# Three-layer relational graph convolution with residual and final layer normalization

A Trainium2 kernel in raw Bass, and a series of changes to it. Each change is traced through the code, then its result is given.

The kernel runs three layers of a relational graph convolution over 6250 nodes and 106250 edges, then adds the input and normalizes each row. The GpSimd queue gathers source rows into `ring`; the vector engine builds weighted one-hot matrices from edge keys; the tensor engine multiplies the two into `ps_a`, the scalar engine copies the sums out, and the tensor engine applies the relation weights into `ps_o`, which the vector engine adds into `out_t`. At a layer's end `send_blocks` transposes `out_t` in 13 blocks of up to 512 nodes through six PSUM banks, `ps_r`, `ps_a` and `ps_o`. The vector and scalar engines empty these banks into `rows`, from which the sync engine stores to `table` or `out`. Semaphores order the engines, many of them used as credits: `take` waits for one credit and removes it, and each block passes through `block_full` and `block_free`.

## The inputs

The reference program's inputs, by name, type and shape:

~~~text
x: float32 [6250, 128]
src: int32 [106250]
dst: int32 [106250]
edge_type_8: int32 [106250]
L0_gnn_Ws: float32 [3, 8, 128, 128]
L0_gnn_W_roots: float32 [3, 128, 128]
L0_gnn_bs: float32 [3, 128]
~~~

## The kernel

This version passes the check below. Parts that the changes do not touch are left out, as marked.

~~~python
from contextlib import ExitStack
import concourse.bass as bass
from concourse import mybir
F32 = mybir.dt.float32
BF16 = mybir.dt.bfloat16
I32 = mybir.dt.int32
ALU = mybir.AluOpType
ACT = mybir.ActivationFunctionType
AX = mybir.AxisListType
N = 6250
E = 106250
D = 128
R = 8
L = 3
P = 128
EPS = 1e-5
RAW = -(-E // (P * P))
FULL = E // (P * P)
TAIL = (E - FULL * P * P) // P
REST = E - FULL * P * P - TAIL * P
CT = 16
GT = 4
G = 26
LOOKS = [0, 4, 8, 13, 17, 21, 26]
AHEAD = G // 2
PAIR = 2 * GT
NU = -(-E // (P * CT))
UNITS = 4
NU += -NU % UNITS
NT = NU * CT
assert NT % (G * GT) == 0
NL = NT // (G * GT)
WIN = 16
KEYS = R * WIN
BN = 8
CELLS = BN * R
BUCKETS = -(-N // BN)
NEAR = WIN // BN + 1
BWIN = 32
PARTS = 3
NO_TYPE = 2000
BLK = 512
NB = -(-N // BLK)
NS = -(-N // P)
TB = BLK // P
BANKS = 6
PER = NU // UNITS // NB
NTAIL = N - (NS - 1) * P
NPAD = N + WIN
BPAD = BUCKETS + BWIN
def rgcn(nc, x, src, dst, typ, Ws, Wr, bs, out, table):
    with ExitStack() as ctx:
        def sb(name, shape, dt):
            return ctx.enter_context(nc.sbuf_tensor(name, shape, dt))
        def sem(name):
            return ctx.enter_context(nc.semaphore(name))
        def pair(name):
            return [sem(f"{name}{i}") for i in range(2)]
# ... lines 59 to 103 left out
        with ExitStack() as early:
            def sb_early(name, shape, dt):
                return early.enter_context(nc.sbuf_tensor(name, shape, dt))
# ... lines 107 to 128 left out
        ps_a = [ctx.enter_context(nc.psum_tensor(f"ps_a{i}", [P, BLK], F32)) for i in range(2)]
        ps_o = [ctx.enter_context(nc.psum_tensor(f"ps_o{i}", [P, BLK], F32)) for i in range(2)]
        ps_r = [ctx.enter_context(nc.psum_tensor(f"ps_r{i}", [P, BLK], F32)) for i in range(2)]
        ps_c = ps_a + ps_o
        ps_w = [ctx.enter_context(nc.psum_tensor(f"ps_w{i}", [P, BLK], F32)) for i in range(2)]
# ... lines 134 to 171 left out
        sums_ready = [sem(f"sums_ready_{e}") for e in ("pe", "act")]
        rows_full = pair("rows_full")
        table_ready = sem("table_ready")
        idx_full = [sem(f"idx_full{q}") for q in range(G)]
        gathered = [sem(f"gathered{q}") for q in range(G)]
        block_full = [sem(f"block_full{i}") for i in range(BANKS)]
        block_free = [sem(f"block_free{i}") for i in range(BANKS)]
        oh_full = pair("oh_full")
        oh_free = pair("oh_free")
        a_full = pair("a_full")
        a_free = sem("a_free")
        sums_full = pair("sums_full")
        sums_free = pair("sums_free")
        added = sem("added")
        o_full = pair("o_full")
        o_free = pair("o_free")
        r_full_act = pair("r_full_act")
        r_full_dve = pair("r_full_dve")
        r_free = pair("r_free")
        h_free = sem("h_free")
        stats_in = sem("stats_in")
        var_ready = sem("var_ready")
        std_ready = sem("std_ready")
        rstd_ready = sem("rstd_ready")
        shift_ready = sem("shift_ready")
        out_full = sem("out_full")
        def take(eng, credit):
            eng.wait_ge(credit, 1)
            eng.sem_inc(credit, -1)
        def load_value(eng, ap, lo, hi, why):
            _, v = nc.values_load_multi_w_load_instructions(
                ap, engines=[eng.engine], min_val=lo, max_val=hi, skip_runtime_bounds_check_because=why)
            return v
        def load_passes(eng):
            return load_value(eng, passes[0:1, 0:1], 1, BUCKETS + 1, "a span of nodes over the window")[0]
        def load_bases(eng, start, n):
            return load_value(eng, base_k[0:1, bass.ds(start, n)], 0, N, "the chip clamps them to N")
        def load_buckets(eng, start, n):
            return load_value(eng, bucket_k[0:1, bass.ds(start, n)], 0, BUCKETS,
                              "the chip clamps them to the number of buckets")
        def block_cols(n):
            return min(BLK, N - n * BLK)
        def tile_rows(n):
            return min(P, N - n * P)
        def blocks_of(n):
            return range(n * TB, min((n + 1) * TB, NS))
        banks = ps_r + ps_a + ps_o
        block = ctx.enter_context(nc.Block())
        @block.sync
        def _(sp):
            cut = FULL * P * P
            sp.wait_ge(raw_cleared, 3)
            for raw, flat, landed in ((raw_dst, dst, dst_in), (raw_src, src, src_in), (raw_typ, typ, typ_in)):
                sp.dma_start(raw[:, 0:FULL, :], flat[0:cut].rearrange("(b p e) -> p b e", p=P, e=P))\
                  .then_inc(landed, 16)
                sp.dma_start(raw[0:TAIL, FULL, :],
                             flat[cut:cut + TAIL * P].rearrange("(p e) -> p e", e=P))\
                  .then_inc(landed, 16)
                sp.dma_start(raw[TAIL:TAIL + 1, FULL, 0:REST],
                             flat[E - REST:E].rearrange("(p e) -> p e", p=1)).then_inc(landed, 16)
                if raw is raw_dst:
                    sp.dma_start(raw[TAIL:TAIL + 1, FULL, REST:P],
                                 flat[E - (P - REST):E].rearrange("(p e) -> p e", p=1)).then_inc(landed, 16)
                    for tile in range(TAIL + 1, NT - FULL * P):
                        sp.dma_start(raw[tile:tile + 1, FULL, :],
                                     flat[E - P:E].rearrange("(p e) -> p e", p=1)).then_inc(landed, 16)
            whole = (NS - 1) * P
            sp.dma_start(x_rows[:, 0:NS - 1, :], x[0:whole, :].rearrange("(t p) d -> p t d", p=P))\
              .then_inc(x_in, 16)
            sp.dma_start(x_rows[0:NTAIL, NS - 1, :], x[whole:N, :]).then_inc(x_in, 16)
            def load_weights(layer, landed):
                sp.dma_start(w_rel[:, :, :], Ws[bass.ds(layer, 1), :, :, :].rearrange("l r k d -> k (l r) d"))\
                  .then_inc(w_in, 16)
                sp.dma_start(w_root[:, :], Wr[bass.ds(layer, 1), :, :].rearrange("l k d -> (l k) d"))\
                  .then_inc(w_in, 16)
                sp.dma_start(bias[:, :], bs[bass.ds(layer, 1), :].rearrange("l d -> d l"))\
                  .then_inc(w_in, 16)
                sp.wait_ge(w_in, landed)
                sp.sem_inc(w_ready, 1)
            load_weights(0, 48)
            with sp.Fori(1, L) as layer:
                for n in range(NB):
                    take(sp, rows_full[n % 2])
                    lo, cols = n * BLK, block_cols(n)
                    if cols == BLK:
                        sp.dma_start(table[lo:lo + BLK, :].rearrange("(t p) d -> p t d", p=P),
                                     rows[:, n * TB:(n + 1) * TB, :]).then_inc(table_in, 16)
                    else:
                        sp.dma_start(table[lo:N, :], rows[0:cols, n * TB, :]).then_inc(table_in, 16)
                sp.wait_ge(table_in, layer * (16 * NB))
                sp.sem_inc(table_ready, 1)
                take(sp, w_used)
                load_weights(layer, layer * 48 + 48)
            take(sp, h_free)
            sp.dma_start(x_again[:, 0:NS - 1, :], x[0:whole, :].rearrange("(t p) d -> p t d", p=P))\
              .then_inc(x_in, 16)
            sp.dma_start(x_again[0:NTAIL, NS - 1, :], x[whole:N, :]).then_inc(x_in, 16)
            for n in range(NB):
                take(sp, out_full)
                sp.sem_inc(block_free[n % BANKS], 1)
                lo, cols = n * BLK, block_cols(n)
                if cols == BLK:
                    sp.dma_start(out[lo:lo + BLK, :].rearrange("(t p) d -> p t d", p=P),
                                 rows[:, n * TB:(n + 1) * TB, :]).then_inc(out_in, 16)
                else:
                    sp.dma_start(out[lo:N, :], rows[0:cols, n * TB, :]).then_inc(out_in, 16)
            sp.wait_ge(out_in, 16 * NB)
        @block.gpsimd
        def _(pool):
            nc.gpsimd.memset(raw_typ[:, FULL, :], NO_TYPE).then_inc(raw_cleared, 1)
            nc.gpsimd.memset(raw_dst[:, FULL, :], 0).then_inc(raw_cleared, 1)
            nc.gpsimd.memset(raw_src[:, FULL, :], 0).then_inc(raw_cleared, 1)
            nc.gpsimd.memset(ident[:, :], 0.0).then_inc(const_step, 1)
            nc.gpsimd.memset(eps[:, :], EPS).then_inc(const_ready, 1)
            nc.gpsimd.memset(zeros[:, :], 0.0)
            nc.gpsimd.memset(ones[:, :], 1.0)
            nc.gpsimd.memset(inverse[:, :], 0.0)
            nc.gpsimd.memset(count_k[:, :], 0)
            nc.gpsimd.iota(iota_i[:, :], pattern=[[1, P]], base=0, channel_multiplier=0).then_inc(const_ready, 1)
            pool.wait_ge(const_step, 1)
            nc.gpsimd.affine_select(out=ident[:, :], in_=ident[:, :], compare_op=ALU.not_equal, fill=1.0,
                                    base=0, pattern=[[-1, P]], channel_multiplier=1).then_inc(const_ready, 1)
            def gather_ring(source):
                for q in range(G):
                    take(pool, idx_full[q])
                    for t in range(GT):
                        nc.gpsimd.indirect_dma_start(
                            out=ring[:, q, t, :], out_offset=None, in_=source,
                            in_offset=bass.IndirectOffsetOnAxis(ap=idx[:, q, t:t + 1], axis=0))\
                          .then_inc(gathered[q], 16)
            gather_ring(x)
            take(pool, passes_ready[2])
            count_of = load_passes(pool)
            more = load_value(pool, passes[0:1, 2:3], NL - 1, (BUCKETS + 1) * NL, "NL or more, less one")[0]
            with pool.Fori(0, more):
                gather_ring(x)
            with pool.Fori(1, L):
                take(pool, table_ready)
                with pool.Fori(0, count_of):
                    with pool.Fori(0, NL):
                        gather_ring(table)
        @block.vector
        def _(dve):
            def done(ins):
                ins.then_inc(dve_step, 1)
                dve.wait_ge(dve_step, 1)
                dve.sem_inc(dve_step, -1)
# ... lines 319 to 377 left out
            def cells(start, q):
                b = q % 2
                take(dve, cell_free[b])
                nc.vector.tensor_tensor(
                    oh_cell[:, b, :, :],
                    cell_t[:, bass.ds(start + q * GT, GT)].unsqueeze(1).broadcast_to([P, CELLS, GT]),
                    iota_bf[:, :, 0:GT], ALU.is_equal).then_inc(cell_full[b], 1)
            def load_units(entry, n):
                return load_value(dve, count_k[0:1, bass.ds(entry, n)], 0, BUCKETS,
                                  "the chip clamps them to the number of buckets")
            def add_counts(start, h):
                take(dve, unit_free[h])
                take(dve, counted)
                here = inverse[:, bass.ds(start, BWIN)]
                nc.vector.tensor_tensor(here, here, ps_c[h][0:CELLS, 0:BWIN], ALU.add).then_inc(counted, 1)
            take(dve, bkt_rows_ready)
            for b in range(2):
# ... lines 395 to 398 left out
            def first_windows():
                nc.vector.tensor_copy(base_k[:, :], base_0[:, :])
                nc.vector.tensor_copy(bucket_k[:, :], bucket_0[:, :])
                nc.vector.tensor_copy(brel_k[:, :], brel_t[:, 0:NT + AHEAD * GT])
                done(nc.vector.tensor_copy(rel_k[:, :], rel_t[:, 0:NT]))
            dve.sem_inc(counted, 1)
            with dve.Fori(0, counts_of):
                for h in range(UNITS):
                    nc.vector.memset(ps_c[h][0:CELLS, 0:BWIN], 0.0)
                done(nc.vector.tensor_copy(crel_bf[:, :], crel_k[:, :]))
                for h in range(UNITS):
                    dve.sem_inc(unit_free[h], 1)
                with dve.Fori(0, NU // UNITS) as it:
                    start = load_units(it * UNITS, UNITS)
                    for h in range(UNITS):
                        unit = it * UNITS + h
                        add_counts(start[h], h)
                        nc.vector.tensor_tensor(
                            count_bkt[:, h, :, :],
                            crel_bf[:, bass.ds(unit * CT, CT)].unsqueeze(1).broadcast_to([P, BWIN, CT]),
                            iota_bf[:, 0:BWIN, :], ALU.is_equal)
                        nc.vector.tensor_tensor(
                            count_cell[:, h, :, :],
                            cell_t[:, bass.ds(unit * CT, CT)].unsqueeze(1).broadcast_to([P, CELLS, CT]),
                            iota_bf[:, :, :], ALU.is_equal).then_inc(unit_full[h], 1)
                start = load_units(NU, UNITS)
                for h in range(UNITS):
                    add_counts(start[h], h)
                nc.vector.tensor_scalar(count_k[:, :], count_k[:, :], float(BWIN), float(BUCKETS),
                                        ALU.add, ALU.min)
                done(nc.vector.tensor_scalar(crel_k[:, :], crel_k[:, :], float(BWIN), None, ALU.subtract))
            dve.wait_ge(counted, 1)
            done(nc.vector.tensor_scalar(inverse[:, :], inverse[:, :], 1.0, None, ALU.max))
            done(nc.vector.reciprocal(inverse[:, :], inverse[:, :]))
            done(nc.vector.tensor_copy(inv_parts[:, :, 0], inverse[:, :]))
            done(nc.vector.tensor_tensor(inv_rest[:, :], inverse[:, :], inv_parts[:, :, 0], ALU.subtract))
            done(nc.vector.tensor_copy(inv_parts[:, :, 1], inv_rest[:, :]))
            done(nc.vector.tensor_tensor(inv_parts[:, :, 2], inv_rest[:, :], inv_parts[:, :, 1], ALU.subtract))
            def next_windows():
                nc.vector.tensor_scalar(base_k[:, :], base_k[:, :], float(WIN), float(N), ALU.add, ALU.min)
                nc.vector.tensor_scalar(bucket_k[:, :], bucket_k[:, :], float(WIN // BN), float(BUCKETS), ALU.add, ALU.min)
                nc.vector.tensor_scalar(brel_k[:, :], brel_k[:, :], float(WIN // BN), None, ALU.subtract)
                done(nc.vector.tensor_scalar(rel_k[:, :], rel_k[:, :], float(WIN), None, ALU.subtract))
            def which_bucket(start, tiles):
                nc.vector.tensor_tensor(
                    oh_bkt[:, 0:tiles, :],
                    brel_k[:, bass.ds(start, tiles)].unsqueeze(2).broadcast_to([P, tiles, NEAR]),
                    iota_bf[:, 0:NEAR, 0].unsqueeze(1).broadcast_to([P, tiles, NEAR]), ALU.is_equal)\
                    .then_inc(weights_step, 1)
            def pick(r, tiles):
                take(dve, weights_full[r])
                take(dve, weights_step)
                nc.vector.tensor_tensor(
                    picked[:, 0:tiles, :, :],
                    ps_w[r][:, 0:tiles * NEAR * PARTS].rearrange("p (c w k) -> p c w k", w=NEAR, k=PARTS),
                    oh_bkt[:, 0:tiles, :].unsqueeze(3).broadcast_to([P, tiles, NEAR, PARTS]), ALU.mult)\
                    .then_inc(weights_step, 1)
            def add_parts(start, r, tiles):
                take(dve, weights_step)
                dve.sem_inc(weights_free[r], 1)
                nc.vector.tensor_reduce(weight[:, bass.ds(start, tiles)],
                                        picked[:, 0:tiles, :, :].rearrange("p c w k -> p c (w k)"),
                                        AX.X, ALU.add).then_inc(weights_step, 1)
            def keys():
                done(nc.vector.tensor_tensor(key[:, :], typ_t[:, 0:NT], rel_k[:, :], ALU.add))
                done(nc.vector.scalar_tensor_tensor(key[:, :], rel_k[:, :], 0.0, key[:, :], ALU.is_ge, ALU.mult))
                done(nc.vector.scalar_tensor_tensor(key[:, :], rel_k[:, :], float(WIN), key[:, :],
                                                    ALU.is_lt, ALU.mult))
            def weigh(first, q, t):
                b, col = q % 2, first + (q * GT + t)
                ins = nc.vector.tensor_scalar(
                    onehot[:, b, t, :], iota_1[:, :], key[:, bass.ds(col, 1)],
                    weight[:, bass.ds(col, 1)], ALU.is_equal, ALU.mult)
                if t + 1 == GT:
                    ins.then_inc(oh_full[b], 1)
            def refill(first, q):
                take(dve, oh_free[q % 2])
                nc.vector.tensor_copy(idx[:, q, :], src_t[:, bass.ds(first + (G + q) * GT, GT)])\
                  .then_inc(idx_full[q], 1)
            def add_out(start, q, t):
                b, at = q // 2 % 2, (q % 2 * GT + t) * WIN
                here = out_t[:, bass.ds(start[t], WIN)]
                take(dve, added)
                nc.vector.tensor_tensor(here, here, ps_o[b][:, at:at + WIN], ALU.add).then_inc(added, 1)
            def slot(first, q):
                looks = q in LOOKS[:-1]
# ... lines 485 to 513 left out
            def layer_sums():
                with dve.Fori(0, count_of):
                    dve.sem_inc(windows_full, 1)
                    keys()
                    first_looked = (LOOKS[4] - LOOKS[3]) * GT
                    for q in range(AHEAD):
                        cells(-GT, q + 1)
                        if q == LOOKS[4] - LOOKS[3] + 1:
                            which_bucket(0, first_looked)
                            pick(1, first_looked)
                            add_parts(0, 1, first_looked)
                            take(dve, weights_step)
                    take(dve, root_added)
                    with dve.Fori(0, NL) as it:
                        first = it * (G * GT)
                        for q in range(2):
                            for t in range(GT):
                                weigh(first, q, t)
                        for q in range(G + 2):
                            slot(first, q)
                    dve.wait_ge(added, 1)
                    for s in sums_ready:
                        dve.sem_inc(s, 1)
                    for r in range(2):
                        take(dve, weights_full[r])
                        dve.sem_inc(weights_free[r], 1)
                    take(dve, windows_free)
                    next_windows()
            dve.sem_inc(added, 1)
            take(dve, first_ready)
            with dve.Fori(0, L - 1):
                layer_sums()
                for n in range(1, NB, 2):
                    take(dve, block_full[n % BANKS])
                    part, tiles = tile_rows(n * TB), len(blocks_of(n))
                    done(nc.vector.tensor_scalar(
                        rows[0:part, n * TB:n * TB + tiles, :],
                        banks[n % BANKS][0:part, 0:tiles * D].rearrange("p (t d) -> p t d", d=D),
                        0.0, None, ALU.max))
                    dve.sem_inc(rows_full[1], 1)
                    dve.sem_inc(block_free[n % BANKS], 1)
                first_windows()
            layer_sums()
            def tile_of(n, s):
                return banks[n % BANKS][0:tile_rows(s), (s - n * TB) * D:(s - n * TB + 1) * D]
            def take_stats(n):
                take(dve, block_full[n % BANKS])
                for s in blocks_of(n):
                    ins = nc.vector.bn_stats(stats[0:tile_rows(s), s, :], tile_of(n, s))
                ins.then_inc(stats_in, 1)
            def take_moments(n):
                dve.wait_ge(stats_in, n + 1)
                for s in blocks_of(n):
                    part = tile_rows(s)
                    ins = nc.vector.bn_aggr(moments[0:part, s, :], stats[0:part, s, :])
                ins.then_inc(var_ready, 1)
            def invert(n):
                dve.wait_ge(std_ready, n + 1)
                part, lo, hi = tile_rows(n * TB), n * TB, n * TB + len(blocks_of(n))
                nc.vector.reciprocal(rstd[0:part, lo:hi], std[0:part, lo:hi]).then_inc(rstd_ready, 1)
                dve.wait_ge(rstd_ready, n + 1)
                nc.vector.scalar_tensor_tensor(shift[0:part, lo:hi], moments[0:part, lo:hi, 0], -1.0,
                                               rstd[0:part, lo:hi], ALU.mult, ALU.mult)\
                    .then_inc(shift_ready, 1)
            for n in range(NB + 2):
                if n < NB:
                    take_stats(n)
                if 0 <= n - 2:
                    invert(n - 2)
                if 0 <= n - 1 < NB:
                    take_moments(n - 1)
        @block.scalar
        def _(act):
            def done(ins):
                ins.then_inc(act_step, 1)
                act.wait_ge(act_step, 1)
                act.sem_inc(act_step, -1)
            act.sem_inc(a_free, 1)
            act.wait_ge(const_ready, 3)
            nc.scalar.activation(std[:, 0:1], eps[:, :], ACT.Sqrt)
            def to_columns(to):
                for b in range(2):
                    lo, hi = b * BLK, min((b + 1) * BLK, RAW * P)
                    take(act, r_full_act[b])
                    done(nc.scalar.copy(to[:, lo:hi], ps_r[b][:, 0:hi - lo]))
                    act.sem_inc(r_free[b], 1)
            act.wait_ge(src_in, 16 * 3)
            done(nc.scalar.copy(f_src[:, :, :], raw_src[:, :, :]))
            act.sem_inc(src_ready, 1)
            to_columns(src_t)
            early = G - -(-5 * RAW // GT)
            for q in range(early):
                nc.scalar.copy(idx[:, q, :], src_t[:, q * GT:(q + 1) * GT]).then_inc(idx_full[q], 1)
            act.wait_ge(typ_in, 16 * 3)
            done(nc.scalar.activation(f_typ[:, :, :], raw_typ[:, :, :], ACT.Copy, bias=1.0, scale=float(WIN)))
            act.sem_inc(typ_ready, 1)
            to_columns(rel_t)
            to_columns(brel_t)
            to_columns(cell_t)
            act.sem_inc(bkt_rows_ready, 1)
            to_columns(typ_t)
            for q in range(early, G):
                nc.scalar.copy(idx[:, q, :], src_t[:, q * GT:(q + 1) * GT]).then_inc(idx_full[q], 1)
            def root_block(n, b):
                cols = block_cols(n)
                take(act, r_full_act[b])
                done(nc.scalar.activation(out_t[:, n * BLK:n * BLK + cols], ps_r[b][:, 0:cols],
                                          ACT.Identity, bias=bias[:, 0:1]))
                act.sem_inc(r_free[b], 1)
            def clear_pad():
                done(nc.scalar.activation(out_t[:, N:NPAD], ident[:, 0:WIN], ACT.Copy, scale=0.0))
            nc.scalar.copy(src_t[:, NT:NT + G * GT], src_t[:, 0:G * GT])
            take(act, base_ready)
            nc.scalar.copy(base_k[:, :], base_0[:, :])
            nc.scalar.copy(bucket_k[:, :], bucket_0[:, :])
            nc.scalar.copy(brel_k[:, :], brel_t[:, 0:NT + AHEAD * GT])
            done(nc.scalar.copy(rel_k[:, :], rel_t[:, 0:NT]))
            act.sem_inc(first_ready, 1)
            for n in range(NB):
# ... lines 633 to 640 left out
            count_of = load_passes(act)
            def turned(q, bank):
                b = q % 2
                take(act, r_full_act[b])
                act.sem_inc(cell_free[b], 1)
                take(act, turned_free[b])
                nc.scalar.copy(oh_cell_t[:, b, :], bank[0:CELLS, :]).then_inc(turned_full[b], 1)
            def evacuate(q):
                a, b, at = q % 2, q // 2 % 2, q % 2 * GT
                take(act, a_full[a])
                act.sem_inc(oh_free[a], 1)
                if q % 2 == 0:
                    take(act, sums_free[b])
                nc.scalar.copy(sums[:, b, :, at:at + GT, :].rearrange("p r t w -> p t r w"),
                               ps_a[a][:, :].rearrange("p (t r w) -> p t r w", r=R, t=GT))\
                  .then_inc(a_free if q % 2 == 0 else sums_full[b], 1)
            def layer_sums():
                with act.Fori(0, count_of):
                    act.sem_inc(root_added, 1)
                    for q in range(AHEAD):
                        turned(q + 1, banks[q % 4])
                    with act.Fori(0, NL):
                        evacuate(0)
                        for q in range(G):
                            if q + 1 < G:
                                evacuate(q + 1)
                            if q >= 1:
                                turned(q - 1, ps_r[(q - 1) % 2])
                        turned(G - 1, ps_r[1])
                    take(act, sums_ready[1])
            with act.Fori(0, L - 1):
                layer_sums()
                for n in range(0, NB, 2):
                    take(act, block_full[n % BANKS])
                    part, tiles = tile_rows(n * TB), len(blocks_of(n))
                    done(nc.scalar.activation(
                        rows[0:part, n * TB:n * TB + tiles, :],
                        banks[n % BANKS][0:part, 0:tiles * D].rearrange("p (t d) -> p t d", d=D), ACT.Relu))
                    act.sem_inc(rows_full[0], 1)
                    act.sem_inc(block_free[n % BANKS], 1)
                done(nc.scalar.activation(h_t[:, 0:N], out_t[:, 0:N], ACT.Relu))
                act.sem_inc(h_ready, 1)
                for n in range(NB):
                    root_block(n, n % 2)
                clear_pad()
            act.sem_inc(h_free, 1)
            layer_sums()
            for n in range(NB + 1):
                if n < NB:
                    part, lo, hi = tile_rows(n * TB), n * TB, n * TB + len(blocks_of(n))
                    act.wait_ge(var_ready, n + 1)
                    nc.scalar.activation(std[0:part, lo:hi], moments[0:part, lo:hi, 1], ACT.Sqrt,
                                         bias=eps[0:part, 0:1]).then_inc(std_ready, 1)
                if n > 0:
                    act.wait_ge(shift_ready, n)
                    for s in blocks_of(n - 1):
                        at, part = (s - (n - 1) * TB) * D, tile_rows(s)
                        ins = nc.scalar.activation(rows[0:part, s, :], banks[(n - 1) % BANKS][0:part, at:at + D],
                                                   ACT.Identity, bias=shift[0:part, s:s + 1],
                                                   scale=rstd[0:part, s:s + 1])
                    ins.then_inc(out_full, 1)
        @block.tensor
        def _(pe):
            for b in range(2):
                pe.sem_inc(r_free[b], 1)
                pe.sem_inc(sums_free[b], 1)
                pe.sem_inc(o_free[b], 1)
                pe.sem_inc(turned_free[b], 1)
                pe.sem_inc(cell_free[b], 1)
                pe.sem_inc(weights_free[b], 1)
            pe.wait_ge(const_ready, 3)
            def to_columns(raw):
                for b in range(2):
                    take(pe, r_free[b])
                    for n in range(b * TB, min((b + 1) * TB, RAW)):
                        ins = nc.tensor.transpose(ps_r[b][:, (n - b * TB) * P:(n - b * TB + 1) * P],
                                                  raw[:, n, :], ident[:, :])
                    ins.then_inc(r_full_act[b], 1)
            take(pe, src_ready)
            to_columns(f_src)
            take(pe, low_ready)
            for b in range(2):
                take(pe, r_free[b])
                for n in range(b * TB, min((b + 1) * TB, RAW)):
                    ins = nc.tensor.matmul(ps_r[b][0:1, (n - b * TB) * P:(n - b * TB + 1) * P],
                                           low[:, n:n + 1], ident[:, :], start=True, stop=True)
                ins.then_inc(r_full_dve[b], 1)
            take(pe, rel_ready)
            to_columns(f_dst)
# ... lines 730 to 743 left out
            def take_r():
                for b in range(2):
                    take(pe, r_free[b])
            def give_r():
                for b in range(2):
                    pe.sem_inc(r_free[b], 1)
            def send_blocks(transpose):
                for n in range(NB):
                    if n >= BANKS:
                        take(pe, block_free[n % BANKS])
                    for s in blocks_of(n):
                        ins = transpose(banks[n % BANKS], s, (s - n * TB) * P, tile_rows(s))
                    ins.then_inc(block_full[n % BANKS], 1)
                for i in range(BANKS):
                    take(pe, block_free[i])
            def to_rows(bank, s, at, part):
                return nc.tensor.transpose(bank[0:part, at:at + D], out_t[:, s * P:s * P + part], ident[:, :])
            def root_block(n, b):
                take(pe, r_free[b])
                nc.tensor.matmul(ps_r[b][:, 0:block_cols(n)], w_root[:, :],
                                 h_t[:, n * BLK:n * BLK + block_cols(n)],
                                 start=True, stop=True).then_inc(r_full_act[b], 1)
            def count_units():
                for h in range(UNITS):
                    take(pe, unit_full[h])
                    for t in range(CT):
                        ins = nc.tensor.matmul(ps_c[h][0:CELLS, 0:BWIN], count_cell[:, h, :, t],
                                               count_bkt[:, h, :, t], start=(t == 0), stop=(t == CT - 1))
                    ins.then_inc(unit_free[h], 1)
            take(pe, passes_ready[0])
            count_of = load_passes(pe)
            rest = load_value(pe, passes[0:1, 3:4], NU // UNITS - (NB - 1) * PER, BUCKETS * NU,
                              "what the other blocks leave of it")[0]
            pe.wait_ge(x_in, 32)
            for n in range(NB):
                b = n % 2
                take(pe, r_free[b])
                for s in blocks_of(n):
                    part, at = tile_rows(s), (s - n * TB) * P
                    ins = nc.tensor.transpose(ps_r[b][:, at:at + part], x_rows[0:part, s, :],
                                              ident[0:part, 0:part])
                ins.then_inc(r_full_act[b], 1)
                if n == 0 or PER > 1:
                    with pe.Fori(0, rest if n == 0 else PER):
# ... lines 788 to 793 left out
            for n in range(NB):
                root_block(n, n % 2)
            def turn(q, bank):
                b = q % 2
                take(pe, cell_full[b])
                for t in range(GT):
                    ins = nc.tensor.matmul(bank[0:CELLS, t * P:(t + 1) * P], oh_cell[:, b, :, t], ident_bf[:, :],
                                           start=True, stop=True)
                ins.then_inc(r_full_act[b], 1)
            def look_up(start, q):
                b = (q + G) % 2
# ... lines 805 to 810 left out
                for t in range(GT):
                    at = ((q % G - LOOKS[u]) * GT + t) * NEAR * PARTS
                    ins = nc.tensor.matmul(ps_w[r][:, at:at + NEAR * PARTS], oh_cell_t[:, b, t * P:(t + 1) * P],
                                           inv_parts[:, bass.ds(bucket[t], NEAR), :].rearrange("p w k -> p (w k)"),
                                           start=True, stop=True)
                ins.then_inc(turned_free[b], 1)
                if q % G + 1 == LOOKS[u + 1]:
                    nc.tensor.matmul(ps_w[r][:, BLK - 1:BLK], zeros[:, :], zeros[:, 0:1], start=True, stop=True)\
# ... lines 819 to 821 left out
            def sum_edges(q, target):
                b = q % 2
                take(pe, oh_full[b])
                if b == 0:
                    take(pe, a_free)
                pe.wait_ge(gathered[q], target)
                for t in range(GT):
                    ins = nc.tensor.matmul(ps_a[b][:, t * KEYS:(t + 1) * KEYS], ring[:, q, t, :],
                                           onehot[:, b, t, :], start=True, stop=True)
                ins.then_inc(a_full[b], 1)
            def apply_types(u):
                b = u % 2
                take(pe, sums_full[b])
                take(pe, o_free[b])
                for r in range(R):
                    ins = nc.tensor.matmul(ps_o[b][:, 0:PAIR * WIN], w_rel[:, r, :],
                                           sums[:, b, r, :, :].rearrange("p t w -> p (t w)"),
                                           start=(r == 0), stop=(r == R - 1))
                ins.then_inc(o_full[b], 1)
            def layer_sums():
                take_r()
                with pe.Fori(0, count_of):
                    take(pe, windows_full)
                    turn(G - AHEAD, banks[0])
                    turn(G - AHEAD + 1, banks[1])
                    for q in range(-AHEAD, 0):
                        if q + 2 < 0:
                            turn(q + 2 + G, banks[(q + 2 + AHEAD) % 4])
                        look_up(AHEAD * GT, q)
                    with pe.Fori(0, NL) as it:
                        pe.reg_add(done_of, done_of, GT * 16)
                        target = pe.snap(done_of)
                        after = it * (G * GT) + AHEAD * GT
                        sum_edges(0, target)
                        for q in range(G):
                            if q + 1 < G:
                                sum_edges(q + 1, target)
                            if q % 2 == 1:
                                apply_types(q // 2)
                            if q >= 1:
                                turn(q - 1, ps_r[(q - 1) % 2])
                            if q >= 2:
                                look_up(after, q - 2)
                        turn(G - 1, ps_r[1])
                        look_up(after, G - 2)
                        look_up(after, G - 1)
                    pe.sem_inc(windows_free, 1)
                    take(pe, sums_ready[0])
            with pe.Fori(0, L - 1):
                layer_sums()
                pe.sem_inc(w_used, 1)
                send_blocks(to_rows)
                give_r()
                take(pe, w_ready)
                take(pe, h_ready)
                for n in range(NB):
                    root_block(n, n % 2)
            layer_sums()
            def with_residual(bank, s, at, part):
                nc.tensor.matmul(bank[0:part, at:at + D], out_t[:, s * P:s * P + part], ident[:, :],
                                 start=True, stop=False)
                return nc.tensor.matmul(bank[0:part, at:at + D], ident[0:part, 0:part], x_again[0:part, s, :],
                                        start=False, stop=True)
            pe.wait_ge(x_in, 64)
            send_blocks(with_residual)
_INS = ["x", "src", "dst", "edge_type_8", "L0_gnn_Ws", "L0_gnn_W_roots", "L0_gnn_bs"]
def kernel(**inputs):
    import numpy as _np
    import concourse.bacc as _bacc
    from concourse import mybir as _mybir
    from concourse.bass_utils import run_bass_kernel_spmd as _run
    nc = _bacc.Bacc("TRN2", target_bir_lowering=False, num_devices=1)
    arrays, args = {}, []
    for name in _INS:
        a = _np.ascontiguousarray(inputs[name])
        arrays[f"in_{name}"] = a
        args.append(nc.dram_tensor(f"in_{name}", a.shape, _mybir.dt.from_np(a.dtype), kind="ExternalInput").ap())
    out = nc.dram_tensor("out_rows", (N, D), F32, kind="ExternalOutput").ap()
    table = nc.dram_tensor("node_table", (N, D), F32, kind="Internal").ap()
    rgcn(nc, *args, out, table)
    r = _run(nc, [arrays], core_ids=[0])
    return r.results[0]["out_rows"]
~~~

## The check

Each version is built for the chip and then run in the instruction-level simulator with its race detector on. The run must end, and the outputs must be finite and agree with the reference within bounds. A version can fail by a data race (a PSUM bank conflict among them), a semaphore race, a deadlock, NaN or inf, wrong values, a read of memory that it has not written, or a refusal by the build. The simulator fills memory that was never written with NaN and refuses most reads of bytes that still belong to an earlier tile.

## Change 1, to the kernel above

~~~diff
--- before.py
+++ after.py
@@ -189,6 +189,7 @@
         r_full_dve = pair("r_full_dve")
         r_free = pair("r_free")
         h_free = sem("h_free")
+        residual_in = sem("residual_in")
         stats_in = sem("stats_in")
         var_ready = sem("var_ready")
         std_ready = sem("std_ready")
@@ -268,7 +269,6 @@
             sp.dma_start(x_again[0:NTAIL, NS - 1, :], x[whole:N, :]).then_inc(x_in, 16)
             for n in range(NB):
                 take(sp, out_full)
-                sp.sem_inc(block_free[n % BANKS], 1)
                 lo, cols = n * BLK, block_cols(n)
                 if cols == BLK:
                     sp.dma_start(out[lo:lo + BLK, :].rearrange("(t p) d -> p t d", p=P),
@@ -543,23 +543,30 @@
             take(dve, first_ready)
             with dve.Fori(0, L - 1):
                 layer_sums()
-                for n in range(1, NB, 2):
+                for n in range(0, NB, 2):
                     take(dve, block_full[n % BANKS])
                     part, tiles = tile_rows(n * TB), len(blocks_of(n))
                     done(nc.vector.tensor_scalar(
                         rows[0:part, n * TB:n * TB + tiles, :],
                         banks[n % BANKS][0:part, 0:tiles * D].rearrange("p (t d) -> p t d", d=D),
                         0.0, None, ALU.max))
-                    dve.sem_inc(rows_full[1], 1)
+                    dve.sem_inc(rows_full[0], 1)
                     dve.sem_inc(block_free[n % BANKS], 1)
                 first_windows()
             layer_sums()
-            def tile_of(n, s):
-                return banks[n % BANKS][0:tile_rows(s), (s - n * TB) * D:(s - n * TB + 1) * D]
+            def add_residual(n):
+                b, part, tiles = n % BANKS, tile_rows(n * TB), len(blocks_of(n))
+                take(dve, block_full[b])
+                nc.vector.tensor_tensor(
+                    rows[0:part, n * TB:n * TB + tiles, :], x_again[0:part, n * TB:n * TB + tiles, :],
+                    banks[b][0:part, 0:tiles * D].rearrange("p (t d) -> p t d", d=D), ALU.add)\
+                    .then_inc(residual_in, 1)
             def take_stats(n):
-                take(dve, block_full[n % BANKS])
+                dve.wait_ge(residual_in, n + 1)
+                dve.sem_inc(block_free[n % BANKS], 1)
                 for s in blocks_of(n):
-                    ins = nc.vector.bn_stats(stats[0:tile_rows(s), s, :], tile_of(n, s))
+                    part = tile_rows(s)
+                    ins = nc.vector.bn_stats(stats[0:part, s, :], rows[0:part, s, :])
                 ins.then_inc(stats_in, 1)
             def take_moments(n):
                 dve.wait_ge(stats_in, n + 1)
@@ -575,13 +582,16 @@
                 nc.vector.scalar_tensor_tensor(shift[0:part, lo:hi], moments[0:part, lo:hi, 0], -1.0,
                                                rstd[0:part, lo:hi], ALU.mult, ALU.mult)\
                     .then_inc(shift_ready, 1)
-            for n in range(NB + 2):
+            dve.wait_ge(x_in, 64)
+            for n in range(NB + 3):
                 if n < NB:
-                    take_stats(n)
-                if 0 <= n - 2:
-                    invert(n - 2)
+                    add_residual(n)
                 if 0 <= n - 1 < NB:
-                    take_moments(n - 1)
+                    take_stats(n - 1)
+                if 0 <= n - 2 < NB:
+                    take_moments(n - 2)
+                if 0 <= n - 3:
+                    invert(n - 3)
         @block.scalar
         def _(act):
             def done(ins):
@@ -670,13 +680,13 @@
                     take(act, sums_ready[1])
             with act.Fori(0, L - 1):
                 layer_sums()
-                for n in range(0, NB, 2):
+                for n in range(1, NB, 2):
                     take(act, block_full[n % BANKS])
                     part, tiles = tile_rows(n * TB), len(blocks_of(n))
                     done(nc.scalar.activation(
                         rows[0:part, n * TB:n * TB + tiles, :],
                         banks[n % BANKS][0:part, 0:tiles * D].rearrange("p (t d) -> p t d", d=D), ACT.Relu))
-                    act.sem_inc(rows_full[0], 1)
+                    act.sem_inc(rows_full[1], 1)
                     act.sem_inc(block_free[n % BANKS], 1)
                 done(nc.scalar.activation(h_t[:, 0:N], out_t[:, 0:N], ACT.Relu))
                 act.sem_inc(h_ready, 1)
@@ -694,10 +704,9 @@
                 if n > 0:
                     act.wait_ge(shift_ready, n)
                     for s in blocks_of(n - 1):
-                        at, part = (s - (n - 1) * TB) * D, tile_rows(s)
-                        ins = nc.scalar.activation(rows[0:part, s, :], banks[(n - 1) % BANKS][0:part, at:at + D],
-                                                   ACT.Identity, bias=shift[0:part, s:s + 1],
-                                                   scale=rstd[0:part, s:s + 1])
+                        part = tile_rows(s)
+                        ins = nc.scalar.activation(rows[0:part, s, :], rows[0:part, s, :], ACT.Identity,
+                                                   bias=shift[0:part, s:s + 1], scale=rstd[0:part, s:s + 1])
                     ins.then_inc(out_full, 1)
         @block.tensor
         def _(pe):
@@ -877,13 +886,7 @@
                 for n in range(NB):
                     root_block(n, n % 2)
             layer_sums()
-            def with_residual(bank, s, at, part):
-                nc.tensor.matmul(bank[0:part, at:at + D], out_t[:, s * P:s * P + part], ident[:, :],
-                                 start=True, stop=False)
-                return nc.tensor.matmul(bank[0:part, at:at + D], ident[0:part, 0:part], x_again[0:part, s, :],
-                                        start=False, stop=True)
-            pe.wait_ge(x_in, 64)
-            send_blocks(with_residual)
+            send_blocks(to_rows)
 _INS = ["x", "src", "dst", "edge_type_8", "L0_gnn_Ws", "L0_gnn_W_roots", "L0_gnn_bs"]
 def kernel(**inputs):
     import numpy as _np
~~~

The change moves the final residual add from tensor-engine matmuls to a vector-engine add into `rows`, normalizes `rows` in place, has the vector engine return `block_free`, and swaps the even and odd ReLU blocks. Two things are to be checked: whether each `block_free` credit follows the read of its bank in `add_residual`, and whether every access to `rows` is ordered against its earlier readers and writers.

`send_blocks` makes 13 takes of `block_free`: 7 for blocks 6 to 12 and 6 in its closing loop. In the last layer `take_stats` gives one credit per block, 13 in all, and the sync engine's increment is gone. Each credit stands behind `dve.wait_ge(residual_in, n + 1)`. The add that reads `banks[b]` raises `residual_in` itself; the Trainium skill's PSUM page states that such updates fire on completion and that the vector queue is strict FIFO. So blocks 0 to n have been read. The credit comes one trip after the add and is needed only for block n + 6 or, for the last six blocks, the closing loop, so no circle closes.

Earlier readers of `rows` include the table stores. `dve.wait_ge(x_in, 64)` needs the `x_again` loads, which the sync engine issues after its last `table_in` wait. `bn_stats` waits on `residual_in`. The in-place activation waits on `shift_ready`, reached through `stats_in`, `var_ready` and `std_ready`; the store takes `out_full`. In the ReLU loops 7 even blocks raise `rows_full[0]` and 6 odd ones `rows_full[1]`, matching `rows_full[n % 2]`.

Verdict: it passes the check.

Result: the version passed the check.

## Change 2, on top of change 1

~~~diff
--- before.py
+++ after.py
@@ -269,6 +269,7 @@
             sp.dma_start(x_again[0:NTAIL, NS - 1, :], x[whole:N, :]).then_inc(x_in, 16)
             for n in range(NB):
                 take(sp, out_full)
+                sp.sem_inc(block_free[n % BANKS], 1)
                 lo, cols = n * BLK, block_cols(n)
                 if cols == BLK:
                     sp.dma_start(out[lo:lo + BLK, :].rearrange("(t p) d -> p t d", p=P),
~~~

The change makes the sync engine increment `block_free[n % BANKS]` after it takes `out_full` for each block of the output loop. Two things are to be checked: whether every `take` of `block_free` in the last `send_blocks` passes only after `add_residual` has read that bank's previous block, and whether the increments of `block_free` across all engines match the tensor engine's takes.

`add_residual(n)` reads `banks[n % BANKS]`, and `take_stats(n)` credits that bank once `residual_in` reaches n + 1. The sync engine now adds a second credit behind each `out_full`. Bank 0, `ps_r[0]`, serves blocks 0, 6 and 12. Block 0 thus yields two credits: one from `take_stats(0)`, one behind its `out_full`, which depends on the vector engine only up to `invert(0)` in trip 3. The take for block 6 uses one, and the take for block 12 can pass on the other.

Neither credit covers the read of block 6. The takes for blocks 7 to 11 do not help: the vector engine's credit for block 5 is issued in trip 6 behind `add_residual(6)`, but its wait is `residual_in` at 6, which covers adds 0 to 5. The transpose of block 12 can therefore write `ps_r[0]` while the add of block 6 reads it. By the Trainium skill's PSUM page such a pair collides without arbitration.

The counts show the surplus: 26 increments against 13 takes, and 6 against 3 on bank 0. The bank's write and read are a data race.

Verdict: it fails with a data race.

Result: the version failed with a data race.

~~~text
PsumBankConflict: PSUM bank conflict (core 0): PE WRITE(ps_r0) and the earlier DVE READ(ps_r0) both use PSUM bank 4, partitions 0-31, and nothing orders them: the earlier instruction is DVE instruction #7016 and engine PE is only synchronized with DVE instructions through #7014. Two engines may not access one 2048-byte PSUM bank within the same 32-partition quadrant at the same time, reads included and whether or not their bytes overlap (here partitions 0-127 on DVE and 0-105 on PE): the bank is one single-ported RAM per partition and the hardware does not arbitrate. On trn2 the NEFF runs to completion and NRT reports TRAINIUM_NC_ERROR_TYPE_PSUM_COLLISION (NRT_EXEC_COMPLETED_WITH_ERR, code 1004), a colliding read can return corrupted data and a colliding Activation or DVE write is mostly dropped; measured for every pairing of a PE write, an Activation read or write and a DVE read or write in one block, clean across quadrants and across banks. Order the two with a semaphore wait, or put them on different banks. (neuron-cc's scheduler fences such pairs, in a pass concourse does not run; Tile serializes the accesses to each PSUM bank.)
[cut]
~~~

## Change 3, on top of change 1

~~~diff
--- before.py
+++ after.py
@@ -421,9 +421,8 @@
                             count_cell[:, h, :, :],
                             cell_t[:, bass.ds(unit * CT, CT)].unsqueeze(1).broadcast_to([P, CELLS, CT]),
                             iota_bf[:, :, :], ALU.is_equal).then_inc(unit_full[h], 1)
-                start = load_units(NU, UNITS)
-                for h in range(UNITS):
-                    add_counts(start[h], h)
+                for h in range(2):
+                    add_counts(NU + h, h)
                 nc.vector.tensor_scalar(count_k[:, :], count_k[:, :], float(BWIN), float(BUCKETS),
                                         ALU.add, ALU.min)
                 done(nc.vector.tensor_scalar(crel_k[:, :], crel_k[:, :], float(BWIN), None, ALU.subtract))
@@ -540,7 +539,6 @@
                     take(dve, windows_free)
                     next_windows()
             dve.sem_inc(added, 1)
-            take(dve, first_ready)
             with dve.Fori(0, L - 1):
                 layer_sums()
                 for n in range(0, NB, 2):
@@ -617,7 +615,6 @@
             act.wait_ge(typ_in, 16 * 3)
             done(nc.scalar.activation(f_typ[:, :, :], raw_typ[:, :, :], ACT.Copy, bias=1.0, scale=float(WIN)))
             act.sem_inc(typ_ready, 1)
-            to_columns(rel_t)
             to_columns(brel_t)
             to_columns(cell_t)
             act.sem_inc(bkt_rows_ready, 1)
~~~

The change replaces the closing `add_counts` over `UNITS` loaded offsets with two calls at `NU + h`, and removes the vector engine's take of `first_ready` and the scalar engine's `to_columns(rel_t)`. Two things are to be checked: whether every unit's last counts reach their place in `inverse` with `unit_free` balanced, and whether `rel_t` is filled and each `r_full_act` credit is taken for its intended transpose.

In a counting pass `unit_free` receives 4 credits at the start and one for each of the 52 units, 56 in all. The loop takes 13 × 4 = 52. With `range(2)` the close takes 2 more, so two credits stay behind, and the counts of units 50 and 51 in `ps_c[2]` and `ps_c[3]` are never added. Units 48 and 49 go to the windows of `inverse` that start at columns 52 and 53, not to the offsets held in `count_k`. These faults corrupt the weights.

After `to_columns(src_t)`, the scalar engine's next `r_full_act` credits come from the tensor engine's `to_columns(f_dst)`; the `low` matmuls between raise `r_full_dve`. The removed `to_columns(rel_t)` took those credits and wrote `rel_t`. Now `to_columns(brel_t)` takes them and receives the wrong columns.

The scalar engine still executes `done(nc.scalar.copy(rel_k[:, :], rel_t[:, 0:NT]))`, reading 832 unwritten columns. Wrong counts show when outputs are compared. Without `take(dve, first_ready)`, `keys()` has no direct wait on `rel_k`, but it follows the whole counting loop, and `rel_k` is filled by this very copy. The read of `rel_t` is met first.

Verdict: it reads memory that it has not written, or goes out of bounds.

Result: the version read memory that it had not written, or went out of bounds.

~~~text
RuntimeError: Attempt to read data for sbuf tensor rel_t (id: 20) accessed memory that's uninitialized
~~~
